# A change to a kernel

A Trainium2 kernel in raw Bass. Each change is traced through the code before it is run; then its result is given, and at the end why.

## The inputs

From the reference program:

~~~python
kernel_name = 'mk_early_fusion_d2_tok_img256_r4_ecc6dc'
~~~

The reference program's inputs, by name, type and shape:

~~~text
x: float32 [8, 1, 1024, 64]
txt: float32 [8, 32, 64]
L0_tok_d_gamma_batched: float32 [1024, 1024]
L0_tok_Wq: float32 [64, 64]
L0_tok_bq: float32 [64]
L0_tok_Wk: float32 [64, 64]
L0_tok_bk: float32 [64]
L0_tok_Wv: float32 [64, 64]
L0_tok_bv: float32 [64]
L0_tok_Wo: float32 [64, 64]
L0_tok_bo: float32 [64]
L0_tok_prelu_a: float32 []
L0_attn_qkv_w: float32 [64, 192]
L0_attn_qkv_b: float32 [192]
L0_attn_proj_w: float32 [64, 64]
L0_attn_proj_b: float32 [64]
L0_attn_rpb_table: float32 [127, 8]
L0_ffn_gate_w: float32 [64, 16]
L0_ffn_gate_b: float32 [16]
L0_ffn_w1: float32 [16, 64, 128]
L0_ffn_b1: float32 [16, 128]
L0_ffn_w2: float32 [16, 128, 64]
L0_ffn_b2: float32 [16, 64]
L0_ffn_gamma: float32 [64]
L0_ffn_beta: float32 [64]
L1_attn_Wq: float32 [64, 64]
L1_attn_Wkv: float32 [128, 64]
L1_attn_Wproj: float32 [64, 64]
L1_attn_bproj: float32 [64]
L1_ffn_ln1_w: float32 [64]
L1_ffn_ln2_w: float32 [64]
L1_ffn_wq: float32 [64, 64]
L1_ffn_wk: float32 [32, 64]
L1_ffn_wv: float32 [32, 64]
L1_ffn_wo: float32 [64, 64]
L1_ffn_router_w: float32 [8, 64]
L1_ffn_w1: float32 [8, 170, 64]
L1_ffn_w2: float32 [8, 64, 170]
L1_ffn_w3: float32 [8, 170, 64]
~~~

## The kernel

This version passes the check below. Parts that the changes do not touch are left out, as marked.

~~~python
from contextlib import ExitStack
import numpy as np
import concourse.bass as bass
from concourse import mybir
F32 = mybir.dt.float32
BF16 = mybir.dt.bfloat16
U32 = mybir.dt.uint32
ALU = mybir.AluOpType
ACT = mybir.ActivationFunctionType
AX = mybir.AxisListType
P = 128
B = 8
# ... lines 13 to 15 left out
C = 64
NT = 9
# ... lines 18 to 26 left out
    def sb(self, name, shape, dt=F32):
        return self.ctx.enter_context(self.nc.sbuf_tensor(f"{self.stage}_{name}", shape, dt))
# ... lines 29 to 46 left out
        nm = Names(nc, ctx, "cst")
# ... lines 48 to 58 left out
def at_least(eng, sem, value):
    if not isinstance(value, int) or value > 0:
        eng.wait_ge(sem, value)
def by_two(eng, step):
    step(0, 0, True, False)
    for it in range(0, (B - 2) // 2):
# ... lines 65 to 68 left out
    for it in range(0, (B - 2) // 2):
# ... lines 70 to 75 left out
def token_mix(nc, a, const, ps, h_out):
# ... lines 77 to 82 left out
    with ExitStack() as ctx:
        nm = Names(nc, ctx, "mix")
# ... lines 85 to 117 left out
        names = ("w_in", "gam_in", "gt_mm", "gt_cp", "wv_mm", "wv_cp", "wa_made", "wr_made", "wb_made", "wc_made",
                 "hi_made", "rest_made", "mid_made", "low_made", "xt_mm", "xt_cp", "qk_mm", "qhi_made", "qrest_made",
                 "qmid_made", "stacks_made", "v_mm", "v_made", "s_mm", "g_made", "pv_mm", "y_cp", "neg_made", "y_act",
                 "yt_mm", "res_made", "stored", "txt_out")
        S = dict(zip(names, nm.sems(*names)))
# ... lines 123 to 172 left out
        def _(pool):
            def front(b, par):
                pool.wait_ge(S["hi_made"], b + 1)
                pool.tensor_tensor(xrest[:, :, :], x[:, par, :, :], xs[:, :, 0, :], ALU.subtract).then_inc(S["rest_made"], 1)
                pool.wait_ge(S["mid_made"], b + 1)
                pool.tensor_tensor(xs[:, :, 2, :], xrest[:, :, :], xs[:, :, 1, :], ALU.subtract).then_inc(S["low_made"], 1)
# ... lines 179 to 181 left out
        def _(pe):
# ... lines 183 to 219 left out
            def scores(b, par, n, last):
# ... lines 221 to 231 left out
                mm.then_inc(S["s_mm"], 1)
            def weigh(b, par, i):
# ... lines 234 to 240 left out
                mm.then_inc(S["pv_mm"], 1)
# ... lines 242 to 267 left out
        def _(act):
            def front(b, par):
# ... lines 270 to 279 left out
                at_least(act, S["s_mm"], (b - 1) * NS)
# ... lines 281 to 294 left out
            def end(b, par):
                act.wait_ge(S["pv_mm"], (b + 1) * nt)
# ... lines 297 to 322 left out
        def _(dve):
            def rest(i):
                def part(b, par):
                    dve.wait_ge(S["qhi_made"], b * 4 + i + 1)
                    src = hi2[:, i, :] if i < 2 else kA[:, par, (i % 2) * BANK:(i % 2 + 1) * BANK]
                    dve.scalar_tensor_tensor(rest2[:, i, :], ps[:, QK_BANK[i], :], bqk[:, i // 2:i // 2 + 1], src, ALU.add,
                                             ALU.subtract).then_inc(S["qrest_made"], 1)
                return part
            def stack(i):
                def part(b, par):
                    cols = slice((i % 2) * BANK, (i % 2 + 1) * BANK)
                    dve.wait_ge(S["qmid_made"], b * 4 + i + 1)
                    if i < 2:
# ... lines 336 to 338 left out
                        dve.tensor_tensor(q2[0:C, par, cols], rest2[0:C, i, :], mid2[0:C, i, :], ALU.subtract)\
                            .then_inc(S["stacks_made"], 1)
                    else:
                        dve.tensor_copy(kC[0:C, par, cols], kA[0:C, par, cols])
                        dve.tensor_tensor(kC[C:P, par, cols], rest2[C:P, i, :], kB[C:P, par, cols], ALU.subtract)\
# ... lines 344 to 349 left out
            def activate(b, par):
                dve.wait_ge(S["y_cp"], b + 1)
                dve.tensor_scalar(neg[:, :], y[:, :], 0.0, slope[:, 0:1], ALU.min, ALU.mult).then_inc(S["neg_made"], 1)
# ... lines 353 to 358 left out
            def step(b, par, first, last):
                for n in range(NS):
                    dve.wait_ge(S["s_mm"], b * NS + n + 1)
                    at_least(dve, S["pv_mm"], b * nt + n // 2 - 1)
                    dve.tensor_tensor(g[:, n % 4, :], ps[:, n % 2, :], gamT[:, n // 2, (n % 2) * BANK:(n % 2 + 1) * BANK],
                                      ALU.mult).then_inc(S["g_made"], 1)
# ... lines 365 to 368 left out
            dve.tensor_tensor(wr[:, :], wf[:, :], wA[:, :], ALU.subtract).then_inc(S["wr_made"], 1)
            dve.wait_ge(S["wb_made"], 1)
            dve.tensor_tensor(wC[C:P, :], wr[C:P, :], wB[C:P, :], ALU.subtract).then_inc(S["wc_made"], 1)
# ... lines 372 to 385 left out
def heads_prep(nc, a, const, ps, h_in, qt_d, kt_d, qs_d, v_d, vt_d):
    H, D = 8, 8
    R = 64
    with ExitStack() as ctx:
        nm = Names(nc, ctx, "pre")
# ... lines 391 to 399 left out
        qs = nm.sb("qs", [P, NT, H * R], BF16)
# ... lines 401 to 408 left out
        (w_in, w_scaled, zeroed, ones_set, t_in, t_split, consts_set, st_made, agg_made, var_made, root_made,
         rstd_made, xn_made, xt_mm, xt_cp, qkv_mm, hi_made, rest_made, qmid_made, kmid_made, low_made, qt_mm, qt_cp, kt_cp,
         tail_cp, vt_made, q_out, k_out, vt_out, qs_out) = nm.sems(
            "w_in", "w_scaled", "zeroed", "ones_set", "t_in", "t_split", "consts_set", "st_made", "agg_made",
# ... lines 413 to 427 left out
        def _(sp):
            sp.dma_start(w[0:C, :], a["L0_attn_qkv_w"]).then_inc(w_in, 16)
            sp.dma_start(w[C:C + 1, :], a["L0_attn_qkv_b"].rearrange("(o c) -> o c", o=1)).then_inc(w_in, 16)
            sp.dma_start(t126[:, :], a["L0_attn_rpb_table"][126:127, :].broadcast_to([P, H])).then_inc(t_in, 16)
# ... lines 432 to 437 left out
            def step(b, par, ahead):
# ... lines 439 to 448 left out
                sp.dma_start(qs_d[bass.ds(b, 1)].rearrange("b p n -> (b p) n"), qs[:, :, :].rearrange("p t n -> p (t n)"))\
# ... lines 450 to 466 left out
        def _(pool):
            pool.memset(h[:, :, FULL, :], 0.0).then_inc(zeroed, 1)
            pool.memset(qs[:, :, :], 0.0).then_inc(zeroed, 1)
# ... lines 470 to 473 left out
            qh = qs[:, :, :].rearrange("p t (h r) -> p t h r", r=R)
# ... lines 475 to 478 left out
            for b in range(0, B):
                for m in range(NB):
# ... lines 481 to 484 left out
                    pool.tensor_copy(parts(qs, m, 3, 2), src.unsqueeze(2).broadcast_to([P, n * H, 2, D]))\
                        .then_inc(qmid_made, 1)
        @block.tensor
        def _(pe):
# ... lines 489 to 501 left out
            def step(b, par, first, last):
# ... lines 503 to 513 left out
                for c in range(9):
# ... lines 515 to 519 left out
                    if c < 8:
                        src, u = (ks if c % 2 else qs), c // 2
# ... lines 522 to 524 left out
                    else:
                        apart(pe, const)
                        for s, src in enumerate((qs, ks)):
# ... lines 528 to 535 left out
        def _(act):
# ... lines 537 to 546 left out
            def step(b, par, first, last):
# ... lines 548 to 553 left out
                for m in range(NB):
                    n = tiles(m)
                    act.wait_ge(qkv_mm, b * NB + m + 1)
                    for j in range(n):
                        for s, (x, slot0, step) in enumerate(((qs, 0, 1), (ks, 1, 2))):
# ... lines 559 to 586 left out
        def _(dve):
# ... lines 588 to 593 left out
            dve.tensor_scalar(w[:, 0:C], w[:, 0:C], float(D) ** -0.5, None, ALU.mult).then_inc(w_scaled, 1)
            dve.wait_ge(t_in, 16)
# ... lines 596 to 598 left out
            for i in range(3):
# ... lines 600 to 602 left out
                if i < 2:
                    dve.tensor_tensor(t126r[:, i, :], src, kh[:, 0, :, 3 + i], ALU.subtract).then_inc(t_split, 1)
                    dve.wait_ge(t_split, i + 1)
                    src = t126r[:, i, :]
            def norm(b, par):
# ... lines 608 to 620 left out
                for t in range(NT):
                    dve.tensor_scalar(xn[:, t, :], h[:, par, t, :], stats[:, t, 0:1], rstd[:, t:t + 1], ALU.subtract,
                                      ALU.mult).then_inc(xn_made, 1)
            def low(b, m):
                n = tiles(m)
                for s, (x, got, slot, has) in enumerate(((qs, 5, 5, 3), (ks, 0, 0, 2))):
                    dve.wait_ge((qmid_made, kmid_made)[s], b * NB + m + 1)
                    dve.tensor_tensor(parts(x, m, slot, 1)[:, :, 0, :],
                                      rest[:, m, s, 0:n * C].rearrange("p (a d) -> p a d", d=D),
                                      parts(x, m, has, 1)[:, :, 0, :], ALU.subtract).then_inc(low_made, 1)
            def step(b, par, first, last):
                if not last:
                    norm(b + 1, 1 - par)
                for m in range(NB):
# ... lines 635 to 638 left out
                    for s, (x, has) in enumerate(((qs, 0), (ks, 1))):
                        at_least(dve, low_made, (b - 1) * 2 * NB + 2 * m + s + 1)
                        got = ps[:, 3 + m, 0:n * 3 * C].rearrange("p (t c) -> p t c", c=3 * C)[:, :, s * C:(s + 1) * C]
                        dve.tensor_tensor(rest[:, m, s, 0:n * C].rearrange("p (t h d) -> p t h d", t=n, d=D),
                                          got.rearrange("p t (h d) -> p t h d", d=D),
                                          parts(x, m, has, 1)[:, :, 0, :].rearrange("p (t h) d -> p t h d", t=n),
                                          ALU.subtract).then_inc(rest_made, 1)
# ... lines 646 to 677 left out
def attend(nc, a, const, ps, stage, causal, qt_d, kt_d, v_d, vt_d, o_d, corner=None):
    U = 4
    PPB = kt_d.shape[1]
    pairs = B * PPB
# ... lines 682 to 686 left out
    NG, NC, NM = len(groups), sum(len(g) for _, g in groups), len(maxes)
# ... lines 688 to 693 left out
    with ExitStack() as ctx:
        nm = Names(nc, ctx, stage)
# ... lines 696 to 704 left out
        mrow = nm.sb("mrow", [P, NT, 2])
        mrest = nm.sb("mrest", [P, 2, NT, 2])
# ... lines 707 to 714 left out
        (set_up, mpart_set, ms_set, t_in, cor_rest, cor_hi, mask_set, s_mm, p_made, pv_mm, o_cp, mx_mm, mx_red, m_row, m_hi, m_r1,
         m_mid, c_made, t_mm, t_cp) = nm.sems(
            "set_up", "mpart_set", "ms_set", "t_in", "cor_rest", "cor_hi", "mask_set", "s_mm", "p_made", "pv_mm", "o_cp", "mx_mm", "mx_red", "m_row",
            "m_hi", "m_r1", "m_mid", "c_made", "t_mm", "t_cp")
# ... lines 719 to 721 left out
        IT = pairs // U
        NL = 16 * (4 if causal else 5)
        QT = 3
        AHEAD = 3 * round(NM * 0.28 / 3)
        BETWEEN = AHEAD // 3
        assert (NM + QT) % MRING == 0 and AHEAD - BETWEEN >= MRING
        side = ([("max", 1, m) for m in range(AHEAD, NM)] + [("max", 2, m) for m in range(BETWEEN)]
                + [("turn", 1, w) for w in range(QT)] + [("max", 2, m) for m in range(BETWEEN, AHEAD)])
# ... lines 730 to 736 left out
        def ms_rows(col):
            w = P if causal else C
            return ms[:, :, :].rearrange("p t (s r) -> p t s r", r=w)[:, :, :, col]
# ... lines 740 to 744 left out
        def _(sp):
            if not causal:
                sp.dma_start(t126[:, :], a["L0_attn_rpb_table"][126:127, :].broadcast_to([P, 8])).then_inc(t_in, 16)
                sp.dma_start(craw[:, :, :], corner).then_inc(t_in, 16)
# ... lines 749 to 758 left out
            if not causal:
                sp.wait_ge(set_up, 1)
            for u in range(U):
                load(0, u)
            for it in range(1, IT):
                for u in range(U):
                    sp.wait_ge(pv_mm, (it * U + u + 1 - U) * NG)
                    load(it, u)
        @block.gpsimd
        def _(pool):
            if causal:
                pool.memset(mask_kq[:, :], 0.0).then_inc(set_up, 1)
                pool.memset(mask_qk[:, :], 0.0).then_inc(set_up, 1)
                pool.wait_ge(set_up, 2)
# ... lines 773 to 776 left out
            else:
                pool.memset(qT[:, :, :, :], 0.0).then_inc(set_up, 1)
            def step(it):
                for u in range(U):
                    pool.wait_ge(o_cp, (it * U + u + 1) * 3)
# ... lines 782 to 789 left out
            for x in stored:
                pool.wait_ge(x, 16 * 2 * pairs)
        @block.tensor
        def _(pe):
            pe.wait_ge(mask_set if causal else cor_hi, 2 if causal else 3)
            eye = const["eye16"]
            def ring_free(pos, k, last):
# ... lines 797 to 800 left out
                elif last:
                    pe.wait_ge(mx_red, min(pair * NM + n + 1, pairs * NM))
                else:
                    pe.wait_ge(mx_red, pair * NM + n + 1)
            def max_scores(m, u, slot):
# ... lines 806 to 819 left out
                mm.then_inc(mx_mm, 1)
# ... lines 821 to 831 left out
            def side_step(it, u, pos, last):
# ... lines 833 to 838 left out
                if kind == "turn" and n == 0:
                    pe.wait_ge(c_made, k + ahead + 1)
# ... lines 841 to 848 left out
            for m in range(AHEAD):
                if m >= MRING:
                    pe.wait_ge(mx_red, m - MRING + 1)
# ... lines 852 to 854 left out
            def scores(it, u, g, last):
                t, chunks = groups[g]
                for c, (s, i, off) in enumerate(chunks):
                    n = u * NC + first_chunk[g] + c
                    pe.wait_ge(p_made, it * U * NC + n - 3 if n >= 4 else it * U * NC)
# ... lines 860 to 878 left out
                    mm.then_inc(s_mm, 1)
                    for pos in range(cut[first_chunk[g] + c], cut[first_chunk[g] + c + 1]):
                        side_step(it, u, pos, last)
            def values(it, u, g):
                t, chunks = groups[g]
                n0 = u * NC + first_chunk[g]
                if g == 0 or third_last[t - 1] == g - 1:
                    pe.wait_ge(o_cp, (it * U + u) * 3 + t)
                for c, (s, i, off) in enumerate(chunks):
                    pe.wait_ge(p_made, it * U * NC + n0 + c + 1)
# ... lines 889 to 899 left out
                mm.then_inc(pv_mm, 1)
# ... lines 901 to 914 left out
        def _(act):
# ... lines 916 to 931 left out
            def step(it, last):
                def out_third(u, t):
                    act.wait_ge(pv_mm, (it * U + u) * NG + third_last[t] + 1)
                    if t == 0:
                        act.wait_ge(stored[u % 2], (it * (U // 2) + u // 2) * 64)
                    act.activation(o[:, u % 2, t * TH:(t + 1) * TH], ps[:, 7, 0:TH], ACT.Identity).then_inc(o_cp, 1)
                pending = None
                for u in range(U):
                    for g, (t, chunks) in enumerate(groups):
                        for c, (s, i, off) in enumerate(chunks):
                            n = u * NC + first_chunk[g] + c
                            act.wait_ge(s_mm, it * U * NC + n + 1)
                            if n >= RING:
                                old = n - RING
                                act.wait_ge(pv_mm, it * U * NG + (old // NC) * NG + group_of[old % NC] + 1)
                            else:
                                act.wait_ge(pv_mm, it * U * NG)
                            kn = P if s is not None else 64
                            act.activation(p[0:kn, n % RING, off:TH], ps[0:kn, n % 4, off:TH], ACT.Exp)\
                                .then_inc(p_made, 1)
# ... lines 952 to 963 left out
            body(act, step)
        @block.vector
        def _(dve):
            dve.memset(mpart[:, :, :, :], -3e38).then_inc(mpart_set, 1)
            dve.memset(ms[:, :, :], 0.0).then_inc(ms_set, 1)
            dve.wait_ge(ms_set, 1)
            if not causal:
                for col in range(3, 6):
                    dve.memset(ms_rows(col), 1.0)
            if not causal:
                dve.wait_ge(t_in, 32)
                dve.tensor_tensor(cdel[:, 0, :].rearrange("p (m h) -> p m h", h=8), craw[:, :, :],
                                  t126[:, :].unsqueeze(1).broadcast_to([P, 160, 8]), ALU.subtract).then_inc(cor_rest, 1)
                for x in range(3):
                    dve.wait_ge(cor_rest, x + 1)
                    src = cdel[:, x, :].rearrange("p (m h) -> p h m", h=8)
                    dve.tensor_copy(cor[:, :, x, :], src).then_inc(cor_hi, 1)
                    if x < 2:
                        dve.wait_ge(cor_hi, x + 1)
                        dve.tensor_tensor(cdel[:, x + 1, :].rearrange("p (m h) -> p h m", h=8), src, cor[:, :, x, :],
                                          ALU.subtract).then_inc(cor_rest, 1)
            dve.wait_ge(mpart_set, 1)
            def make(k, u):
                for m, (s, j, i, k0, w) in enumerate(maxes):
                    place = (m - AHEAD if m >= AHEAD else side.index(("max", 2, m))) % MRING
                    dve.wait_ge(mx_mm, k * NM + m + 1)
                    n = rows(j)
                    dve.tensor_reduce(mpart[0:n, j, s, i:i + 1], ps[0:n, 4 + place, 0:w], AX.X, ALU.max)\
                        .then_inc(mx_red, 1)
                dve.wait_ge(mx_red, (k + 1) * NM)
                dve.tensor_reduce(mrow[:, :, :], mpart[:, :, :, :], AX.X, ALU.max).then_inc(m_row, 1)
                dve.wait_ge(m_row, k + 1)
                src = mrow
                at_least(dve, t_mm, k * QT)
                dve.tensor_scalar(ms_rows(RM), src[:, :, :], -1.0, None, ALU.mult).then_inc(m_hi, 1)
                dve.wait_ge(m_hi, k + 1)
                dve.scalar_tensor_tensor(mrest[:, 0, :, :], src[:, :, :], -1.0, ms_rows(RM), ALU.mult, ALU.subtract)\
                    .then_inc(m_r1, 1)
                dve.wait_ge(m_r1, k + 1)
                dve.tensor_copy(ms_rows(RM + 1), mrest[:, 0, :, :]).then_inc(m_mid, 1)
                dve.wait_ge(m_mid, k + 1)
                dve.tensor_tensor(ms_rows(RM + 2), mrest[:, 0, :, :], ms_rows(RM + 1), ALU.subtract)\
                    .then_inc(c_made, 1)
            def step(it, last):
                for u in range(U - 1 if last else U):
                    make(it * U + u + 1, (u + 1) % U)
            make(0, 0)
            body(dve, step)
def attend_heads(nc, a, const, ps, qt_d, kt_d, qs_d, v_d, vt_d, o_d, corner):
    stage = "att"
    U, PPB = 4, 4
    pairs = B * PPB
    IT = pairs // U
    D = 8
    DV = D + 1
    QT, MRING, PRING = 2, 3, 4
    units = [(t, i) for t in range(3) for i in (*range(FULL), None)]
    groups = [(t, [(t, i) for i in part]) for t in range(3) for part in ((0, 1), (2, 3), (4, 5), (6, 7), (None,))]
    NU, NG = len(units), len(groups)
    first_unit = [sum(len(g) for _, g in groups[:n]) for n in range(NG)]
    group_of = [n for n, (_, g) in enumerate(groups) for _ in g]
    third_last = [5 * t + 4 for t in range(3)]
# ... lines 1026 to 1032 stand in the diff
    place = [(m - AHEAD if m >= AHEAD else side.index(("max", 2, m))) % MRING for m in range(NM)]
    cut = [len(side) * c // NU for c in range(NU + 1)]
    with ExitStack() as ctx:
        nm = Names(nc, ctx, stage)
        qT = nm.sb("qT", [P, U, N], BF16)
        qm = nm.sb("qm", [P, 2, N], BF16)
        qs = nm.sb("qs", [P, U, NT, P], BF16)
        kT = nm.sb("kT", [P, U, N], BF16)
        kz = nm.sb("kz", [P, U, 2 * TT], BF16)
        qz = nm.sb("qz", [P, U, 2 * TT], BF16)
        v = nm.sb("v", [P, U, NT, 2, 32])
        vt = nm.sb("vt", [64, U, 2, 32])
        p = nm.sb("p", [P, PRING, 2, TH])
        o = nm.sb("o", [P, 2, N])
# ... lines 1047 to 1059 stand in the diff
        block = ctx.enter_context(nc.Block())
        NL = 16 * 9
        def half(s):
            return slice(s * C, (s + 1) * C)
        def body(eng, step):
            for it in range(0, IT - 1):
                step(it, False)
            step(IT - 1, True)
        @block.sync
        def _(sp):
            sp.dma_start(t126[:, :], a["L0_attn_rpb_table"][126:127, :].broadcast_to([P, 8])).then_inc(t_in, 16)
            sp.dma_start(craw[:, :, :], corner).then_inc(t_in, 16)
            def load(it, u):
                bi = bass.ds(it, 1)
                for dst, src in ((kT[:, u, :], kt_d[bi, u].rearrange("b p n -> (b p) n")),
                                 (qT[:, u, :], qt_d[bi, u].rearrange("b p n -> (b p) n")),
                                 (qs[:, u, :, :], qs_d[bi].rearrange("b p (t n) -> (b p) t n", t=NT)[:, :, u * P:(u + 1) * P]),
                                 (v[:, u, :, :, :], v_d[bi, u].rearrange("b p (t s d) -> (b p) t s d", t=NT, s=2)),
                                 (vt[:, u, :, :], vt_d[bi].rearrange("b p (h d) -> (b p) h d", d=32)[:, 2 * u:2 * u + 2, :])):
                    sp.dma_start(dst, src).then_inc(loads[u], 16)
                for x, d in ((kz, kt_d), (qz, qt_d)):
                    for s in range(2):
                        sp.dma_start(x[half(s), u, s * TT:(s + 1) * TT], d[bi, u, half(s), TX:N].rearrange("b p n -> (b p) n"))\
                            .then_inc(loads[u], 16)
            sp.wait_ge(set_up, 2)
            for u in range(U):
                load(0, u)
            for it in range(1, IT):
                for u in range(U):
                    sp.wait_ge(pv_mm, (it * U + u + 1 - U) * NG)
                    load(it, u)
        @block.gpsimd
# ... lines 1092 to 1105 stand in the diff
                pool.wait_ge(x, 16 * 2 * pairs)
        @block.tensor
        def _(pe):
            pe.wait_ge(cor_hi, 3)
            eye = const["eye16"]
            def ring_free(pos, k, last):
                kind, ahead, n = side[pos - MRING]
                pair = k + ahead - (pos < MRING)
                if kind == "turn":
                    pe.wait_ge(t_cp, pair * QT + n + 1)
                elif last:
                    pe.wait_ge(mx_red, min(pair * NM + n + 1, pairs * NM))
                else:
                    pe.wait_ge(mx_red, pair * NM + n + 1)
                apart(pe, const)
            def max_scores(m, u):
                kind, s, j, c = maxes[m]
                bank = 4 + place[m]
                if kind == "full":
                    near = j == 0 and c == 1
                    mm = pe.matmul(ps[:, bank, :], qT[half(s), u, j * P:(j + 1) * P], kT[half(s), u, c * BANK:(c + 1) * BANK],
                                   start=True, stop=not near)
                    if near:
                        for x in range(3):
                            mm = pe.matmul(ps[:, bank, 384:512], eye[:, :], cor[:, 2 * u + s, x, 0:P], start=False, stop=x == 2)
                elif kind == "keys":
                    for t in range(FULL):
                        out = ps[:, bank, t * TT:(t + 1) * TT]
                        mm = pe.matmul(out, qT[half(s), u, t * P:(t + 1) * P], kT[half(s), u, TX:N], start=True, stop=t > 0)
                        if t == 0:
                            for x in range(3):
                                mm = pe.matmul(out, eye[:, :], cor[:, 2 * u + s, x, P:160], start=False, stop=x == 2)
                else:
                    mm = pe.matmul(ps[0:2 * TT, bank, 0:TH], qz[:, u, :], kT[:, u, c * TH:(c + 1) * TH], start=True, stop=True)
                mm.then_inc(mx_mm, 1)
            def turn(w, u, pos):
                bank = ps[:, 4 + pos % MRING, :].bitcast(BF16)
                if w == 0:
                    for t in range(FULL):
                        mm = pe.transpose(bank[:, t * P:(t + 1) * P], qs[:, u, t, :], eye[:, :])
                else:
                    mm = pe.transpose(bank[:, 0:2 * TT], qs[0:2 * TT, u, FULL, :], eye[0:2 * TT, 0:2 * TT])
                mm.then_inc(t_mm, 1)
            def side_step(it, u, pos, last):
                kind, ahead, n = side[pos]
                if last and u + ahead >= U:
                    return
                k, slot = it * U + u, (u + ahead) % U
                if kind == "max" and n == 0:
                    pe.wait_ge(loads[slot], (it + (u + ahead) // U + 1) * NL)
                if kind == "turn" and n == 0:
                    pe.wait_ge(c_made, k + ahead + 1)
                ring_free(pos, k, last)
                if kind == "max":
                    max_scores(n, slot)
                else:
                    turn(n, slot, pos)
            pe.wait_ge(loads[0], NL)
            for m in range(AHEAD):
                if m > 0:
                    pe.wait_ge(mx_red, m)
                max_scores(m, 0)
            for pos in range(len(side)):
                side_step(-1, U - 1, pos, False)
            def scores(it, u, g, last):
                t, parts = groups[g]
                cols = slice(t * TH, (t + 1) * TH)
                for c, (_, i) in enumerate(parts):
                    n = u * NU + first_unit[g] + c
                    pe.wait_ge(p_made, it * U * NU + n - 1 if n >= 2 else it * U * NU)
# ... lines 1176 to 1190 left out
                    mm.then_inc(s_mm, 1)
                    for pos in range(cut[first_unit[g] + c], cut[first_unit[g] + c + 1]):
                        side_step(it, u, pos, last)
            def values(it, u, g):
                t, parts = groups[g]
                n0 = u * NU + first_unit[g]
                if g % 5 == 0:
                    pe.wait_ge(o_cp, (it * U + u) * 3 + t)
                for c, (_, i) in enumerate(parts):
                    pe.wait_ge(p_made, it * U * NU + n0 + c + 1)
# ... lines 1201 to 1209 left out
                            mm = pe.matmul(ps[32 * cg:32 * cg + 32, 7, 0:TH], v[:, u, i, s, :], p[:, r, s, :], start=i < 2,
                                           stop=i == FULL - 1)
                mm.then_inc(pv_mm, 1)
            def step(it, last):
                for u in range(U):
                    for g in range(NG):
                        if u == 0 and g == 0:
                            pe.wait_ge(t_cp, (it * U + 1) * QT)
                            scores(it, 0, 0, last)
                        if g + 1 < NG:
                            scores(it, u, g + 1, last)
                        elif u + 1 < U:
                            pe.wait_ge(t_cp, (it * U + u + 2) * QT)
                            scores(it, u + 1, 0, last)
                        values(it, u, g)
            body(pe, step)
        @block.scalar
        def _(act):
            def turned(k, u, w):
                bank = ps[:, 4 + side.index(("turn", 1, w)) % MRING, :].bitcast(BF16)
                act.wait_ge(t_mm, k * QT + w + 1)
                if w == 0:
                    cp = act.activation(qm[:, u % 2, 0:TX], bank[:, :], ACT.Identity)
                else:
                    for s in range(2):
                        cp = act.activation(qm[half(s), u % 2, TX:N], bank[half(s), s * TT:(s + 1) * TT], ACT.Identity)
                cp.then_inc(t_cp, 1)
            def step(it, last):
                def out_third(u, t):
                    act.wait_ge(pv_mm, (it * U + u) * NG + third_last[t] + 1)
                    if t == 0:
                        act.wait_ge(stored[u % 2], (it * (U // 2) + u // 2) * 64)
                    act.activation(o[:, u % 2, t * TH:(t + 1) * TH], ps[:, 7, 0:TH], ACT.Identity).then_inc(o_cp, 1)
                pending = None
                for u in range(U):
                    for g, (t, parts) in enumerate(groups):
                        for c, (_, i) in enumerate(parts):
                            n = u * NU + first_unit[g] + c
                            act.wait_ge(s_mm, it * U * NU + n + 1)
                            if n >= PRING:
                                old = n - PRING
                                act.wait_ge(pv_mm, it * U * NG + (old // NU) * NG + group_of[old % NU] + 1)
                            else:
                                act.wait_ge(pv_mm, it * U * NG)
                            bank = 2 * (n % 2)
                            if i is None:
                                e = act.activation(p[0:2 * TT, n % PRING, 0, :], ps[0:2 * TT, bank, 0:TH], ACT.Exp)
                            else:
                                e = act.activation(p[:, n % PRING, :, :], ps[:, bank:bank + 2, 0:TH], ACT.Exp)
                            e.then_inc(p_made, 1)
                            if not (last and u == U - 1):
                                for w in range(QT):
                                    if cut[n % NU] <= side.index(("turn", 1, w)) < cut[n % NU + 1]:
                                        turned(it * U + u + 1, (u + 1) % U, w)
                        if pending is not None:
                            out_third(*pending)
                            pending = None
                        if g == third_last[t]:
                            pending = (u, t)
                out_third(*pending)
            for w in range(QT):
                turned(0, 0, w)
# ... lines 1272 to 1278 stand in the diff
            for x in range(3):
                dve.wait_ge(cor_rest, x + 1)
                src = cdel[:, x, :].rearrange("p (m h) -> p h m", h=8)
                dve.tensor_copy(cor[:, :, x, :], src).then_inc(cor_hi, 1)
                if x < 2:
# ... lines 1284 to 1295 stand in the diff
                    elif kind == "keys":
                        red = dve.tensor_reduce(mpart[:, 0:FULL, s, 2],
                                                ps[:, bank, 0:FULL * TT].rearrange("p (t n) -> p t n", n=TT), AX.X, ALU.max)
                    else:
# ... lines 1300 to 1317 stand in the diff
            make(0, 0)
            body(dve, step)
def project(nc, a, const, ps, stage, heads, D, o_d, w_in_d, bias_d, res_d, h_out, least=None):
    NO = o_d.shape[1]
    DV = D + 1
    HR = heads * DV
    with ExitStack() as ctx:
        nm = Names(nc, ctx, stage)
        o = nm.sb("o", [HR, 2, NO, N])
        den = nm.sb("den", [P, NT, heads])
        osum = nm.sb("osum", [HR, 2, N])
        rden = nm.sb("rden", [P, NT, heads])
        att = nm.sb("att", [P, NT, C])
        arest = nm.sb("arest", [P, NT, C])
        xs = nm.sb("xs", [P, 2, NT, 4, C], BF16)
        x1 = nm.sb("x1", [P, NPAD], BF16)
        x2 = nm.sb("x2", [P, NPAD], BF16)
        wf = nm.sb("wf", [P, C])
        wr = nm.sb("wr", [P, C])
        wA = nm.sb("wA", [P, C], BF16)
        wB = nm.sb("wB", [P, C], BF16)
        wC = nm.sb("wC", [P, C], BF16)
        bias = nm.sb("bias", [P, C])
        res = nm.sb("res", [P, 2, NT, C])
        resb = nm.sb("resb", [P, NT, C])
        hn = nm.sb("hn", [P, NT, C])
        names = ("w_in", "wa_made", "wr_made", "wb_made", "wc_made", "tail_set", "sum_made", "ot_mm", "den_made",
                 "rden_made", "att_made", "hi_made", "rest_made", "mid_made", "low_made", "xt_mm", "xt_cp", "resb_made",
                 "y_mm", "hn_made", "stored")
        S = dict(zip(names, nm.sems(*names)))
        o_in = nm.sems("o_in0", "o_in1")
        res_in = nm.sems("res_in0", "res_in1")
        tail_in = nm.sems("tail_in0", "tail_in1")
        block = ctx.enter_context(nc.Block())
        SPAN = [(0, 7), (7, 8), (8, 9)]
        res_b = res_d.rearrange("(b n) c -> b n c", n=N)
        out_b = h_out.rearrange("(b n) c -> b n c", n=N)
        NW = 16 * (3 if bias_d is not None else 2)
        @block.sync
        def _(sp):
            for r in (0, C):
                sp.dma_start(wf[r:r + C, :], w_in_d).then_inc(S["w_in"], 16)
            if bias_d is not None:
                sp.dma_start(bias[:, :], bias_d.rearrange("(o c) -> o c", o=1).broadcast_to([P, C])).then_inc(S["w_in"], 16)
            sp.wait_ge(S["tail_set"], 3)
            def load(b, par):
                at_least(sp, S["sum_made"], b - 1)
                sp.dma_start(o[:, par, :, :], o_d[bass.ds(b, 1)].rearrange("b e r n -> r (b e) n")).then_inc(o_in[par], 16)
            def load_rows(b, par):
                bi = bass.ds(b, 1)
                at_least(sp, S["hn_made"], (b - 1) * 2)
                sp.dma_start(res[:, par, 0:FULL, :], res_b[bi, 0:TX, :].rearrange("b (t p) c -> p (b t) c", p=P)).then_inc(res_in[par], 16)
                sp.dma_start(res[0:TT, par, FULL, :], res_b[bi, TX:N, :].rearrange("b n c -> (b n) c")).then_inc(tail_in[par], 16)
            def store(b):
                bi = bass.ds(b, 1)
                sp.wait_ge(S["hn_made"], b * 2 + 2)
                sp.dma_start(out_b[bi, 0:TX, :].rearrange("b (t p) c -> p (b t) c", p=P), hn[:, 0:FULL, :]).then_inc(S["stored"], 16)
                sp.dma_start(out_b[bi, TX:N, :].rearrange("b n c -> (b n) c"), hn[0:TT, FULL, :]).then_inc(S["stored"], 16)
            for b in range(2):
                load(b, b)
                load_rows(b, b)
            load(2, 0)
# ... lines 1380 to 1392 left out
        def _(pool):
# ... lines 1394 to 1396 left out
            def rest(b, par):
                pool.wait_ge(S["hi_made"], b + 1)
                at_least(pool, S["low_made"], b)
                pool.tensor_tensor(arest[:, :, :], att[:, :, :], xs[:, par, :, 0, :], ALU.subtract).then_inc(S["rest_made"], 1)
            def low(b, par):
                pool.wait_ge(S["mid_made"], b + 1)
                pool.tensor_tensor(xs[:, par, :, 2, :], arest[:, :, :], xs[:, par, :, 1, :], ALU.subtract).then_inc(S["low_made"], 1)
# ... lines 1404 to 1492 left out
        def _(dve):
# ... lines 1494 to 1500 left out
            def front(b, par):
# ... lines 1502 to 1512 left out
                for i, (t0, t1) in enumerate(SPAN):
# ... lines 1514 to 1516 left out
                    dve.tensor_tensor(att[0:n, t0:t1, :].rearrange("p t (h d) -> p (t h) d", d=D), got[:, :, 0:D],
                                      rden[0:n, t0:t1, :].rearrange("p t h -> p (t h)").unsqueeze(2)
                                      .broadcast_to([n, (t1 - t0) * heads, D]), ALU.mult).then_inc(S["att_made"], 1)
# ... lines 1520 to 1539 left out
            dve.tensor_tensor(wr[:, :], wf[:, :], wA[:, :], ALU.subtract).then_inc(S["wr_made"], 1)
            dve.wait_ge(S["wb_made"], 1)
            dve.tensor_tensor(wC[C:P, :], wr[C:P, :], wB[C:P, :], ALU.subtract).then_inc(S["wc_made"], 1)
# ... lines 1543 to 1551 left out
def moe(nc, a, const, ps, stage, relu, E, h_in, outer, h_out, gate_w, gate_b, norm_w, w1_d, b1_d, w3_d, w2_d, b2_d,
# ... lines 1553 to 1558 left out
    U = 2
# ... lines 1560 to 1569 left out
    with ExitStack() as ctx:
        nm = Names(nc, ctx, stage)
# ... lines 1572 to 1628 left out
        S = dict(zip(names, nm.sems(*names)))
# ... lines 1630 to 1706 left out
        def _(pool):
# ... lines 1708 to 1719 left out
            def scale(j, par):
                pool.wait_ge(S["ln_made"], j + 1)
                pool.tensor_tensor(ln[:, 1, :, :], ln[:, 0, :, :], gb[:, 0, :].unsqueeze(1).broadcast_to([P, MT, C]),
                                   ALU.mult).then_inc(S["gamma_made"], 1)
# ... lines 1724 to 1887 left out
        def _(dve):
            def made(j, name):
                dve.wait_ge(S[name], j + 1)
            def norm_stats(j, par):
# ... lines 1892 to 1896 left out
                else:
                    dve.tensor_tensor(cen[:, :, :], h[:, par, :, :], h[:, par, :, :], ALU.mult).then_inc(S["st_made"], 1)
# ... lines 1899 to 1901 left out
                    dve.tensor_scalar(var[:, :], stats[:, :, 0], 1.0 / C, RMS_EPS, ALU.mult, ALU.add)\
                        .then_inc(S["var_made"], 1)
            def aggregate(j, par):
# ... lines 1905 to 1911 left out
                dve.tensor_tensor(cen[:, :, :], h[:, par, :, :], stats[:, :, 0:1].broadcast_to([P, MT, C]), ALU.subtract)\
                    .then_inc(S["cen_made"], 1)
            def norm(j, par):
# ... lines 1915 to 1918 left out
                if relu:
                    made(j, "cen_made")
                    dve.tensor_tensor(xn[:, par, :, :], cen[:, :, :], scale, ALU.mult).then_inc(S["xn_made"], 1)
                else:
                    dve.tensor_tensor(cen[:, :, :], h[:, par, :, :], scale, ALU.mult).then_inc(S["cen_made"], 1)
                    made(j, "cen_made")
                    dve.tensor_tensor(xn[:, par, :, :], cen[:, :, :], nw[:, :].unsqueeze(1).broadcast_to([P, MT, C]),
                                      ALU.mult).then_inc(S["xn_made"], 1)
# ... lines 1927 to 1939 left out
            def gap_(j, par):
                made(j, "max_made")
                dve.tensor_tensor(gap[:, :, :], lg[:, :, :], m8[:, :, 0:1].broadcast_to([P, MT, E]), ALU.subtract)\
# ... lines 1943 to 1954 left out
            def pick(j, par):
# ... lines 1956 to 1964 left out
                if relu:
                    done(dve.tensor_tensor(top[:, :, :], mask[:, :, :], ex[:, :, :], ALU.mult))
                else:
                    done(dve.tensor_reduce(tot[:, 0, :], ex[:, :, :], AX.X, ALU.add))
                    done(dve.reciprocal(tot[:, 1, :], tot[:, 0, :]))
                    done(dve.tensor_tensor(prob[:, :, :], ex[:, :, :], tot[:, 1, :].unsqueeze(2).broadcast_to([P, MT, E]),
                                           ALU.mult))
                    done(dve.tensor_tensor(top[:, :, :], mask[:, :, :], prob[:, :, :], ALU.mult))
            def share(j, par):
# ... lines 1974 to 1978 left out
                done(dve.tensor_tensor(wt[:, :, :], top[:, :, :], tot[:, 4, :].unsqueeze(2).broadcast_to([P, MT, E]),
                                       ALU.mult))
            def parts(j, par):
# ... lines 1982 to 1985 left out
                done(dve.tensor_tensor(wrest[:, :, :], wt[:, :, :], stk[:, :, 0:E], ALU.subtract))
                dve.tensor_copy(stk[:, :, E:2 * E], wrest[:, :, :]).then_inc(S["stk_made"], 1)
                dve.wait_ge(S["stk_made"], j * 3 + 2)
                dve.tensor_tensor(stk[:, :, 2 * E:E3], wrest[:, :, :], stk[:, :, E:2 * E], ALU.subtract)\
# ... lines 1990 to 2004 left out
            def moments(j, par):
# ... lines 2006 to 2012 left out
                dve.tensor_tensor(cen2[:, :, :], y1[:, :, :], stats2[:, :, 0:1].broadcast_to([P, MT, C]), ALU.subtract)\
                    .then_inc(S["end_made"], 1)
            def end_norm(j, par):
# ... lines 2016 to 2019 left out
                dve.tensor_tensor(ln[:, 0, :, :], cen2[:, :, :], rstd2[:, :].unsqueeze(2).broadcast_to([P, MT, C]), ALU.mult)\
# ... lines 2021 to 2030 left out
            def step(k, par, first, last):
                for n in range(NH):
# ... lines 2033 to 2036 left out
                    if not relu:
                        dve.tensor_tensor(sw[0:m, r, :, :], act1[0:m, r, :, :], ps[0:m, WB:WB + 2, 0:EN], ALU.mult)\
# ... lines 2039 to 2043 left out
                    dve.tensor_tensor(g[0:m, r, :, :], src[0:m, r, :, :], ps[0:m, bank:bank + 2, 0:EN], ALU.mult)\
# ... lines 2045 to 2052 left out
            if relu:
                dve.wait_ge(S["rows_in"], NROWS)
                for x in range(3):
# ... lines 2056 to 2059 left out
                    if x < 2:
                        dve.tensor_tensor(b2[:, (x + 1) % 2, :, :], b2[:, x % 2, :, :], b2s[:, x, :, :], ALU.subtract)\
# ... lines 2062 to 2065 left out
def linear_attn(nc, a, const, ps, h_in, o_d):
    H, D = 8, 8
    DV = D + 1
    with ExitStack() as ctx:
        nm = Names(nc, ctx, "lin")
# ... lines 2071 to 2090 left out
        names = ("w_in", "zeroed", "ones_set", "st_made", "agg_made", "var_made", "root_made", "rstd_made",
                 "xn_made", "xt_mm", "xt_cp", "kv_mm", "q_mm", "kneg_made", "qneg_made", "kexp_made", "qexp_made",
                 "kf_made", "qf_made", "va_made", "cx_mm", "cb_made", "o_mm", "o_cp")
        S = dict(zip(names, nm.sems(*names)))
# ... lines 2095 to 2117 left out
        def _(pool):
            pool.memset(h[:, :, FULL, :], 0.0).then_inc(S["zeroed"], 1)
            pool.memset(va[:, :, C:C + 1], 1.0).then_inc(S["ones_set"], 1)
            for b in range(0, B):
                pool.wait_ge(S["o_cp"], b * 3 + 3)
# ... lines 2123 to 2125 left out
        def _(pe):
# ... lines 2127 to 2136 left out
            def step(b, par, first, last):
# ... lines 2138 to 2145 left out
                at_least(pe, S["o_cp"], b * 3)
# ... lines 2147 to 2166 left out
        def _(act):
# ... lines 2168 to 2177 left out
            def step(b, par, first, last):
# ... lines 2179 to 2194 left out
                for j in range(3):
                    act.wait_ge(S["o_mm"], b * 3 + j + 1)
                    act.activation(o[:, j * TH:(j + 1) * TH], ps[0:H * DV, j, 0:TH], ACT.Identity).then_inc(S["o_cp"], 1)
# ... lines 2198 to 2201 left out
        def _(dve):
# ... lines 2203 to 2216 left out
            def norm(b, par):
# ... lines 2218 to 2221 left out
                for t in range(NT):
                    dve.tensor_scalar(xn[:, t, :], h[:, par, t, :], stats[:, t, 0:1], rstd[:, t:t + 1], ALU.subtract,
                                      ALU.mult).then_inc(S["xn_made"], 1)
            def step(b, par, first, last):
# ... lines 2226 to 2250 left out
                dve.tensor_tensor(cb[:, :, 0:D], ps[0:C, 6, 0:C].rearrange("c (h d) -> c h d", d=D), block_of[:, :, 0:D],
                                  ALU.mult).then_inc(S["cb_made"], 1)
                dve.tensor_tensor(cb[:, :, D], ps[0:C, 6, C:C + 1].broadcast_to([C, H]), block_of[:, :, D], ALU.mult)\
# ... lines 2254 to 2257 left out
def causal_prep(nc, a, const, ps, h_in, u_d, qt_d, kt_d, v_d, vt_d):
    HQ, HK, D = 4, 2, 16
    HR = HQ + HK
    with ExitStack() as ctx:
        nm = Names(nc, ctx, "cpr")
# ... lines 2263 to 2283 left out
        qs = nm.sb("qs", [P, NT, HQ, P], BF16)
# ... lines 2285 to 2293 left out
        S = dict(zip(names, nm.sems(*names)))
# ... lines 2295 to 2331 left out
        def _(pool):
            pool.memset(h[:, :, FULL, :], 0.0).then_inc(S["zeroed"], 1)
            pool.memset(qs[:, :, :, :], 0.0).then_inc(S["zeroed"], 1)
# ... lines 2335 to 2356 left out
        def _(pe):
            pe.wait_ge(S["w_in"], 64)
            pe.wait_ge(S["w_scaled"], 1)
            for b in range(0, B):
# ... lines 2361 to 2376 left out
                for c in range(HR + 1):
                    if c < HR:
                        src, i = (qs, c) if c < HQ else (ks, c - HQ)
# ... lines 2380 to 2382 left out
                    else:
                        bank = ps[:, c, :].bitcast(BF16)
                        for i in range(HR):
                            src, j = (qs, i) if i < HQ else (ks, i - HQ)
# ... lines 2387 to 2389 left out
        def _(act):
# ... lines 2391 to 2404 left out
            def step(b, par, first, last):
# ... lines 2406 to 2416 left out
                act.activation(slots(qs, 0, 3), rq[:, :, :, :].rearrange("p t h d -> p (t h) d").unsqueeze(2)
# ... lines 2418 to 2428 left out
                for i, (x, y, slot, step, n) in enumerate(((qs, dq, 3, 1, NT * HQ), (ks, dk, 2, 2, NT * HK))):
# ... lines 2430 to 2440 left out
        def _(dve):
# ... lines 2442 to 2448 left out
            dve.tensor_scalar(w[:, 0:C], w[:, 0:C], 0.25, None, ALU.mult).then_inc(S["w_scaled"], 1)
# ... lines 2450 to 2462 left out
            def norm1(b, par):
# ... lines 2464 to 2468 left out
                for t in range(NT):
                    dve.tensor_scalar(u[:, par, t, :], h[:, par, t, :], stats[:, t, 0:1], rstd[:, 0, t:t + 1], ALU.subtract,
                                      ALU.mult).then_inc(S["u_made"], 1)
                dve.wait_ge(S["u_made"], b * NT + NT)
                dve.tensor_tensor(usq[:, :, :], u[:, par, :, :], u[:, par, :, :], ALU.mult).then_inc(S["usq_made"], 1)
# ... lines 2474 to 2476 left out
                dve.tensor_scalar(var[:, 1, :], ssq[:, :], 1.0 / C, RMS_EPS, ALU.mult, ALU.add).then_inc(S["var2_made"], 1)
            def norm2(b, par):
# ... lines 2479 to 2482 left out
                for t in range(NT):
                    dve.scalar_tensor_tensor(xn[:, t, :], u[:, par, t, :], rstd[:, 1, t:t + 1], nw[:, :], ALU.mult, ALU.mult)\
                        .then_inc(S["xn_made"], 1)
            def step(b, par, first, last):
# ... lines 2487 to 2489 left out
                for c, (t0, t1) in enumerate(TILES):
# ... lines 2491 to 2494 left out
                    dve.tensor_tensor(straight[:, t0:t1, :, :], got, cos[:, t0:t1, :].unsqueeze(2)
                                      .broadcast_to([P, n, HR, D]), ALU.mult).then_inc(S["st_rope"], 1)
                    for lo, hi in ((0, half), (half, 0)):
                        dve.tensor_tensor(turned[:, t0:t1, :, lo:lo + half], got[:, :, :, hi:hi + half],
                                          sin[:, t0:t1, lo:lo + half].unsqueeze(2).broadcast_to([P, n, HR, half]), ALU.mult)\
# ... lines 2500 to 2508 left out
                for i, (x, y, slot) in enumerate(((qs, dq, 0), (ks, dk, 1))):
                    dve.wait_ge(S["hi_made"], b * 2 + i + 1)
                    dve.tensor_tensor(y[:, :, :], flat[i], slots(x, slot, 1)[:, :, 0, :], ALU.subtract)\
                        .then_inc(S["rest_made"], 1)
                for i, (x, y, has, slot) in enumerate(((qs, dq, 3, 5), (ks, dk, 2, 0))):
                    dve.wait_ge(S["mid_made"], b * 2 + i + 1)
                    dve.tensor_tensor(slots(x, slot, 1)[:, :, 0, :], y[:, :, :], slots(x, has, 1)[:, :, 0, :], ALU.subtract)\
# ... lines 2516 to 2641 left out
~~~

## The check

Each version is built for the chip and then run in the instruction-level simulator with its race detector on. The run must end, and the outputs must be finite and agree with the reference within bounds. A version can fail by a data race, a semaphore race, a deadlock, NaN or inf, wrong values, a read of memory that it has not written, or a refusal by the build. The simulator fills memory that was never written with NaN and refuses most reads of bytes that still belong to an earlier tile.

## Change 1, to the kernel above

~~~diff
--- before.py
+++ after.py
@@ -1026,7 +1026,7 @@
     maxes = [("full", s, j, c) for j in range(FULL) for c in range(2) for s in range(2)]
     maxes += [("keys", s, 0, 0) for s in range(2)] + [("query", 0, 0, c) for c in range(3)]
     NM = len(maxes)
-    AHEAD, BETWEEN = 9, 3
+    AHEAD, BETWEEN = 9, 6
     side = ([("max", 1, m) for m in range(AHEAD, NM)] + [("max", 2, m) for m in range(BETWEEN)]
             + [("turn", 1, w) for w in range(QT)] + [("max", 2, m) for m in range(BETWEEN, AHEAD)])
     assert len(side) % MRING == 0
@@ -1047,13 +1047,15 @@
         mpart = nm.sb("mpart", [P, NT, 2, 3])
         mrow = nm.sb("mrow", [P, NT, 2])
         mrest = nm.sb("mrest", [P, NT, 2])
+        mneg = nm.sb("mneg", [P, NT, 2])
+        zero = nm.sb("zero", [P, NT, 2])
         t126 = nm.sb("t126", [P, 8])
         cor = nm.sb("cor", [P, 8, 3, 160], BF16)
         craw = nm.sb("craw", [P, 160, 8])
         cdel = nm.sb("cdel", [P, 3, 160 * 8])
-        (set_up, mrow_set, t_in, cor_rest, cor_hi, s_mm, p_made, pv_mm, o_cp, mx_mm, mx_red, m_row, m_hi, m_r1, m_mid,
+        (set_up, mrow_set, t_in, cor_rest, cor_hi, s_mm, p_made, pv_mm, o_cp, mx_mm, mx_red, m_row, m_neg, m_hi, m_r1, m_mid,
          c_made, t_mm, t_cp) = nm.sems(
-            "set_up", "mrow_set", "t_in", "cor_rest", "cor_hi", "s_mm", "p_made", "pv_mm", "o_cp", "mx_mm", "mx_red", "m_row",
+            "set_up", "mrow_set", "t_in", "cor_rest", "cor_hi", "s_mm", "p_made", "pv_mm", "o_cp", "mx_mm", "mx_red", "m_row", "m_neg",
             "m_hi", "m_r1", "m_mid", "c_made", "t_mm", "t_cp")
         stored = nm.pool_dma(const, 2)
         loads = nm.sems("load0", "load1", "load2", "load3")
@@ -1092,14 +1094,33 @@
         def _(pool):
             pool.memset(kz[:, :, :], 0.0).then_inc(set_up, 1)
             pool.memset(qz[:, :, :], 0.0).then_inc(set_up, 1)
+            pool.memset(mrow[:, :, :], 0.0).then_inc(mrow_set, 1)
+            pool.memset(zero[:, :, :], 0.0).then_inc(mrow_set, 1)
+            def row_maxima(k, u):
+                def ms_rows(x):
+                    return qs[:, u, :, :].rearrange("p t (s r) -> p t s r", r=C)[:, :, :, x]
+                pool.wait_ge(m_row, (k + 1) * 3)
+                pool.tensor_tensor(mneg[:, :, :], zero[:, :, :], mrow[:, :, :], ALU.subtract).then_inc(m_neg, 1)
+                pool.wait_ge(m_neg, k + 1)
+                pool.tensor_copy(ms_rows(0), mneg[:, :, :]).then_inc(m_hi, 1)
+                pool.wait_ge(m_hi, k + 1)
+                pool.tensor_tensor(mrest[:, :, :], mneg[:, :, :], ms_rows(0), ALU.subtract).then_inc(m_r1, 1)
+                pool.wait_ge(m_r1, k + 1)
+                pool.tensor_copy(ms_rows(1), mrest[:, :, :]).then_inc(m_mid, 1)
+                pool.wait_ge(m_mid, k + 1)
+                pool.tensor_tensor(ms_rows(2), mrest[:, :, :], ms_rows(1), ALU.subtract).then_inc(c_made, 1)
             def step(it):
                 for u in range(U):
+                    if it * U + u + 1 < pairs:
+                        row_maxima(it * U + u + 1, (u + 1) % U)
                     pool.wait_ge(o_cp, (it * U + u + 1) * 3)
                     for g in range(4):
                         s, par = g // 2, g % 2
                         r = (2 * u + s) * DV
                         dst = o_d[bass.ds(it, 1), par, r:r + DV, :].rearrange("b p n -> (b p) n")
                         pool.dma_start(dst, o[32 * g:32 * g + DV, u % 2, :]).then_inc(stored[u % 2], 16)
+            pool.wait_ge(mrow_set, 2)
+            row_maxima(0, 0)
             for it in range(0, IT):
                 step(it)
             for x in stored:
@@ -1272,7 +1293,6 @@
             body(act, step)
         @block.vector
         def _(dve):
-            dve.memset(mrow[:, :, :], 0.0).then_inc(mrow_set, 1)
             dve.wait_ge(t_in, 32)
             dve.tensor_tensor(cdel[:, 0, :].rearrange("p (m h) -> p m h", h=8), craw[:, :, :],
                               t126[:, :].unsqueeze(1).broadcast_to([P, 160, 8]), ALU.subtract).then_inc(cor_rest, 1)
@@ -1284,12 +1304,12 @@
                     dve.wait_ge(cor_hi, x + 1)
                     dve.tensor_tensor(cdel[:, x + 1, :].rearrange("p (m h) -> p h m", h=8), src, cor[:, :, x, :],
                                       ALU.subtract).then_inc(cor_rest, 1)
-            dve.wait_ge(mrow_set, 1)
+            dve.wait_ge(mrow_set, 2)
             def make(k, u):
-                def ms_rows(x):
-                    return qs[:, u, :, :].rearrange("p t (s r) -> p t s r", r=C)[:, :, :, x]
                 for m, (kind, s, j, c) in enumerate(maxes):
                     dve.wait_ge(mx_mm, k * NM + m + 1)
+                    if m == 0:
+                        at_least(dve, m_row, k * 3)
                     bank = 4 + place[m]
                     if kind == "full":
                         red = dve.tensor_reduce(mpart[:, j, s, c:c + 1], ps[:, bank, :], AX.X, ALU.max)
@@ -1300,18 +1320,10 @@
                         red = dve.tensor_reduce(mpart[0:2 * TT, FULL, 0, c:c + 1], ps[0:2 * TT, bank, 0:TH], AX.X, ALU.max)
                     red.then_inc(mx_red, 1)
                 dve.wait_ge(mx_red, (k + 1) * NM)
+                at_least(dve, m_neg, k)
                 dve.tensor_reduce(mrow[:, 0:FULL, :], mpart[:, 0:FULL, :, :], AX.X, ALU.max).then_inc(m_row, 1)
                 for s in range(2):
                     dve.tensor_reduce(mrow[0:2 * TT, FULL, s:s + 1], mpart[0:2 * TT, FULL, 0, :], AX.X, ALU.max).then_inc(m_row, 1)
-                dve.wait_ge(m_row, (k + 1) * 3)
-                dve.tensor_scalar(ms_rows(0), mrow[:, :, :], -1.0, None, ALU.mult).then_inc(m_hi, 1)
-                dve.wait_ge(m_hi, k + 1)
-                dve.scalar_tensor_tensor(mrest[:, :, :], mrow[:, :, :], -1.0, ms_rows(0), ALU.mult, ALU.subtract)\
-                    .then_inc(m_r1, 1)
-                dve.wait_ge(m_r1, k + 1)
-                dve.tensor_copy(ms_rows(1), mrest[:, :, :]).then_inc(m_mid, 1)
-                dve.wait_ge(m_mid, k + 1)
-                dve.tensor_tensor(ms_rows(2), mrest[:, :, :], ms_rows(1), ALU.subtract).then_inc(c_made, 1)
             def step(it, last):
                 for u in range(U - 1 if last else U):
                     make(it * U + u + 1, (u + 1) % U)
~~~

### Trace

**Step 1. The hunks in order.**
- `AHEAD, BETWEEN = 9, 6`: alters `side`, `place`, and which ring positions (banks 4 to 6) hold turns and pair k+2 maxima.
- New SBUF `mneg` and `zero`, each [P, NT, 2] fp32; new semaphore `m_neg`, in both the tuple and the name list.
- Pool: `mrow` and `zero` memsets on `mrow_set`; new `row_maxima(k, u)` touching `mneg`, `mrest`, `qs`, with `m_neg`, `m_hi`, `m_r1`, `m_mid`, `c_made`; called before the loop and in `step` ahead of the stores.
- DVE: `mrow` memset removed; `mrow_set` wait becomes 2.
- DVE `make`: `at_least(dve, m_row, k * 3)` at m == 0, `at_least(dve, m_neg, k)` before the `mrow` writes, split chain removed.

**Step 2. The ring tables.** With FULL = 8 (NT = 9 and a tail), NM = 32 + 2 + 3 = 37. `side` has m 9..36 at positions 0..27, pair k+2's m 0..5 at 28..33, turns at 34 and 35, and m 6..8 at 36..38. The length is 39, and 39 % 3 = 0, so the assert holds. `place` for m 0..8 is 1,2,0,1,2,0,0,1,2; m = 9 has place 0. The turns are at 34 % 3 = 1 and 35 % 3 = 2. PE uses `pos % MRING` for a turn, and ACT uses `side.index(("turn", 1, w)) % MRING`: both give banks 5 and 6. For maxima PE and DVE both read `place[m]`. All parties agree.

**Step 3. Is each bank free when PE rewrites it?** `ring_free` looks at `side[pos - MRING]`. Position 34 looks at 31, pair k+2 m = 3, place 1, and waits for `mx_red` (k+2)·37+4. Position 36 looks at 33, m = 5, place 0: (k+2)·37+6. Positions 37 and 38 look at the turns, `t_cp` (k+1)·2+1 and +2. Position 0 of the next trip looks at `side[-3]`, m = 6, pair k+2−1, place 0. Each is the bank's previous user.
In the prologue, `mx_red >= m` before max m makes all earlier maxima reduced, so m = 5 and m = 6 sharing bank 4 do not meet. Then `side_step(-1, 3, pos, False)` has k = −1: position 0 waits 7, position 1 waits 8, position 2 waits 9, all of pair 0. These are the right counts.

**Step 4. Unit placement of the turns.** `cut[c] = 39c // 27`: cut[24] = 34, cut[25] = 36, so both turns follow unit 24's scores. ACT tests the same `cut` and calls `turned` after unit 24's Exp. PE has issued `s_mm` for unit 24 before the turns, so ACT reaches them; position 37 (unit 26) waits `t_cp`, which ACT gives before Exp of unit 25. PE's unit 25 needs `p_made` only up to unit 23, given its n − 1 count. No cycle there.

**Step 5. Can Pool's new place in the stream deadlock?** Pool's order is row_maxima(0), row_maxima(1), store 0, row_maxima(2), store 1, and so on. In PE's step for pair k the turn needs `c_made` k+2, from row_maxima(k+1). Pool reaches it after `o_cp` k·3, whose last increment is pair k−1's third third; ACT issues that after group 0 of pair k, before unit 24. row_maxima(k+1) also needs `m_row` (k+2)·3 from make(k+1), which needs positions 0..27 of step k and `m_neg >= k+1`, given by row_maxima(k), already passed.
Does ACT's `stored` wait close a loop? Pair k's t = 0 copy needs the store of pair k−2, which Pool issues before row_maxima(k); that one is finished before step k begins, since step k−1's turns needed it. PE gets `o_cp` and moves on to position 27. No cycle.

**Step 6. More maxima between: does DVE reach them?** Position 31 waits for pair k+2's m = 0. DVE must leave make(k+1) first, which needs only `m_neg >= k+1`, and its new `m_row >= (k+2)*3` is its own three increments already issued. It does not wait for `c_made`, so reductions 0..5 of pair k+2 proceed while Pool splits. The loads wait stays at position 28, needing `pv_mm` only for pairs up to k−2.

**Step 7. Last trip.** With it = 7, u = 2 (pair 30), ahead 2 entries return; the turn at 34 waits min(32·37+4, 32·37) = 1184, the total of all reductions. `c_made` 32 comes from Pool's call with 31 < 32. At u = 3 every side entry returns, Pool's guard is false, and DVE makes U − 1 calls. Counts match.

**Step 8. First writes and initial values.** `mrow` and `zero` are memset by Pool, both counted in `mrow_set`; Pool waits 2 before row_maxima(0), and DVE waits 2 before writing `mrow`. Rows 64..127 of `mrow[:, FULL]` keep zero, so nothing unwritten is read. `mneg` is wholly written before `m_neg`.

**Step 9. Buffers that are reused.** `mrow`: DVE rewrites it in make(k) after `m_neg >= k`, and the sole reader is the `mneg` subtraction of pair k−1. `mpart`: the reducer's reads end with `m_row` k·3, waited before the first overwrite at m == 0. `mneg`: its readers end with `m_hi` and `m_r1`, both waited by Pool in the same call.
`mrest` is the sharp one: Pool has no wait on `c_made` of pair k before the next `mrest` write. That write follows `m_row` of pair k+1, hence `mx_mm` for m ≥ 9 of pair k+1, which PE issues after the turn that waited for `c_made` k+1. The read is therefore complete.

**Step 10. `qs` under a new writer.** Pool writes `ms_rows` over DMA-loaded bytes. `m_row` follows DVE's `mx_mm` wait, which follows PE's `pe.wait_ge(loads[slot], ...)` for all nine loads (NL = 16·9). The reload waits `pv_mm` of the same slot's older pair; PE's values there come after the turn that waited `c_made`. Pool's read of `ms_rows(0)` and `ms_rows(1)` is before that `c_made`, through `m_r1` and the final operation.

**Step 11. Pool chain itself.** The Trainium skill, in its GPSIMD engine reference, says consecutive Pool instructions do not order the cores and that a completion wait does. Here every producer is followed by a wait: `m_neg`, `m_hi`, `m_r1`, `m_mid`. All operands are SBUF, no PSUM. The patterns have three dims (partition, t, s), with steps staying inside a partition. Pool already makes fp32 to bf16 copies and mixed subtractions in this kernel.

**Step 12. Values.** 0 − mrow is exactly −mrow apart from the sign of zero; hi is its bf16 form, `mrest` = mneg − hi equals the former scalar_tensor_tensor, and the middle and low parts match. Columns 0, 1, 2 of each C-wide half are unchanged. The two new tensors hold 144 bytes per partition, and there is one new semaphore; the total cannot be formed. The body of `apart` and lines 1176 to 1190 are left out, and neither is changed.

**Step 13. Weighing.** Nothing certain or possible was found. The riskiest new access is Pool's write of `mrest` and `qs` without a `c_made` wait of its own; `pe.wait_ge(c_made, k + ahead + 1)` before the turn, carried through `mx_mm` and `m_row`, closes it. The `mrow` handover is closed by `at_least(dve, m_neg, k)`. The version is expected to pass.

Verdict before the run: it passes the check (chance of passing: 90 in 100).

### Result

The version passed the check. It also gave the right result on a Trainium2 chip.

## Why change 1 passed

A near version failed with a data race:

~~~text
RaceCondition: Single-core race (core 0)
WRITE(att_mrow) without proper synchronization with prior op WRITE(att_mrow) which is Pool instruction #76, but this WRITE is only synchronized with Pool instructions through #75.
Prior Instruction I-5518 :  PL Memset out=[dt.float32@att_mrow_set:[[18, 128], [1, 18]]] mode=Const constant=0  update:S[att_mrow_set]++1
Current Instruction I-20487 : DVE TensorReduce wait:S[att_mx_red]>=37 out=[dt.float32@att_mrow_set:[[18, 128], [1, 16]]] in=[dt.float32@att_mpart_set:[[54, 128], [3, 16], [1, 3]]] op=AluOpType.max axis=AxisListType.X  update:S[att_m_row]++1
~~~

From that version to this one:

~~~diff
--- before.py
+++ after.py
@@ -1305,4 +1305,5 @@
                     dve.tensor_tensor(cdel[:, x + 1, :].rearrange("p (m h) -> p h m", h=8), src, cor[:, :, x, :],
                                       ALU.subtract).then_inc(cor_rest, 1)
+            dve.wait_ge(mrow_set, 2)
             def make(k, u):
                 for m, (kind, s, j, c) in enumerate(maxes):
~~~

It holds because each hand-over between DVE and Pool has its own wait. The easiest place to break is the first write of `mrow`, whose memset moved from the vector queue to Pool. DVE's first reduction into `mrow` writes 16 of its 18 columns over that memset.

The printed waits before `make(0, 0)` do not otherwise cover the memset. SP waits `set_up` 2, which covers only the `kz` and `qz` memsets; the loads, PE and `mx_mm` then carry that order to DVE. The `mrow` memset comes next on Pool and increments only `mrow_set`.

The near version lacks `dve.wait_ge(mrow_set, 2)`. Its message fits: Pool Memset #76 on `att_mrow` is unordered with the DVE TensorReduce, synchronized only through #75. The rule comes from the message and code: of two overlapping writes on two engines, the later one must be synchronized with the earlier one's engine through at least that earlier write. Before the change DVE itself did the memset and waited `mrow_set` 1.

Later trips are closed by `at_least(dve, m_neg, k)` before `mrow` is rewritten, and by Pool's `m_row` wait before it is read. `BETWEEN = 6` stays sound because `ring_free` follows `side`: position 34 waits for m = 3 of pair k+2, and positions 37 and 38 wait for the two turn copies.

The trace in hindsight. The forecast was right. Step 8 decided it: it names both memsets and DVE's wait for 2 before writing `mrow`, though it never says that `set_up` alone would leave that write unordered.

Step 5 is partly false: "ACT issues that after group 0 of pair k". When k is a multiple of 4, the final `out_third(*pending)` of the previous `step` issues it before group 0. The no-cycle finding stands, since that is earlier.

The pass settles the space left open in step 12. The unseen body of `apart` and the omitted lines were not relied on for a finding.

To carry over. When an initial memset moves to another engine, look for something that synchronizes with that engine through at least that memset before the first overlapping write, such as a wait on that memset's own semaphore; a path through earlier memsets on the same queue does not cover it.
